# A change to a kernel

A Trainium2 kernel in raw Bass. Each change is traced through the code before it is run; then its result is given, and at the end why.

## The inputs

From the reference program:

~~~python
kernel_name = 'mk_sandwich_d1_jaxref_r4_80e32a'
_drawn_inputs = setup_inputs
def setup_inputs(seed: int=0):
    np.random.seed(seed)
    _w = jnp.asarray
    def _L0_attn_setup():
        import jax, jax.numpy as jnp
        import numpy as np
        EPS = 1e-06
        def _l2_norm(t):
            inv = 1.0 / jnp.linalg.norm(t, ord=2, axis=-2)
            return t * inv[:, None, :]
        key = jax.random.key(seed)
        ks = jax.random.split(key, 8)
        B, C, D = (16, 512, 256)
        s = 1.0 / np.sqrt(D)
        return {'x': jax.random.normal(ks[0], (B, C, D), dtype=jnp.float32), 'Wq': jax.random.normal(ks[1], (D, D), dtype=jnp.float32) * s, 'bq': jnp.zeros((D,), dtype=jnp.float32), 'Wk': jax.random.normal(ks[2], (D, D), dtype=jnp.float32) * s, 'bk': jnp.zeros((D,), dtype=jnp.float32), 'Wv': jax.random.normal(ks[3], (D, D), dtype=jnp.float32) * s, 'bv': jnp.zeros((D,), dtype=jnp.float32), 'gamma': jax.random.normal(ks[4], (1,), dtype=jnp.float32) * 0.1}
    _L0_attn_in = _L0_attn_setup()
    def _L0_ffn_setup():
        import jax, jax.numpy as jnp
        import numpy as np
        B, S, D, E, H, DO = (4, 512, 256, 8, 1024, 256)
        TOP_K = 2
        LN_EPS = 1e-05
        key = jax.random.key(seed)
        ks = jax.random.split(key, 9)
        s = 0.02
        return {'x': jax.random.normal(ks[0], (B, S, D), dtype=jnp.float32), 'W1': jax.random.normal(ks[1], (E, D, H), dtype=jnp.float32) * s, 'b1': jnp.zeros((E, H), dtype=jnp.float32), 'W2': jax.random.normal(ks[2], (E, H, DO), dtype=jnp.float32) * s, 'b2': jnp.zeros((E, DO), dtype=jnp.float32), 'gate_W': jax.random.normal(ks[3], (D, E), dtype=jnp.float32) * s, 'shared_W': jax.random.normal(ks[4], (D, DO), dtype=jnp.float32) * s, 'shared_b': jnp.zeros((DO,), dtype=jnp.float32), 'gamma': jnp.ones((DO,), dtype=jnp.float32), 'beta': jnp.zeros((DO,), dtype=jnp.float32)}
    _L0_ffn_in = _L0_ffn_setup()
    _d = {'L0_attn_x': _L0_attn_in['x'], 'L0_attn_Wq': _L0_attn_in['Wq'], 'L0_attn_bq': _L0_attn_in['bq'], 'L0_attn_Wk': _L0_attn_in['Wk'], 'L0_attn_bk': _L0_attn_in['bk'], 'L0_attn_Wv': _L0_attn_in['Wv'], 'L0_attn_bv': _L0_attn_in['bv'], 'L0_attn_gamma': _L0_attn_in['gamma'], 'L0_ffn_W1': _L0_ffn_in['W1'], 'L0_ffn_b1': _L0_ffn_in['b1'], 'L0_ffn_W2': _L0_ffn_in['W2'], 'L0_ffn_b2': _L0_ffn_in['b2'], 'L0_ffn_gate_W': _L0_ffn_in['gate_W'], 'L0_ffn_shared_W': _L0_ffn_in['shared_W'], 'L0_ffn_shared_b': _L0_ffn_in['shared_b'], 'L0_ffn_gamma': _L0_ffn_in['gamma'], 'L0_ffn_beta': _L0_ffn_in['beta']}
    _x0 = _d['L0_attn_x']
    _d['L0_attn_x'] = jax.random.normal(jax.random.fold_in(jax.random.key(seed), 1), (8, 512, 256), dtype=_x0.dtype)
    del _x0
    return _d
def setup_inputs(seed=0):
    import zlib
    import numpy as np
    out = dict(_drawn_inputs(seed))
    spreads = {'L0_attn_bq': (0.0, 2.0),
     'L0_attn_bk': (0.0, 2.0),
     'L0_attn_bv': (0.0, 2.0),
     'L0_ffn_b1': (0.0, 0.1),
     'L0_ffn_b2': (0.0, 0.1),
     'L0_ffn_shared_b': (0.0, 0.1),
     'L0_ffn_gamma': (1.0, 0.2),
     'L0_ffn_beta': (0.0, 0.1)}
    factors = {'L0_attn_Wq': 34.271, 'L0_attn_Wk': 33.859, 'L0_attn_Wv': 36.575}
    for name, (base, spread) in spreads.items():
        noise = np.random.default_rng([zlib.crc32(name.encode()), seed]).standard_normal(out[name].shape)
        drawn = base * np.exp(spread * noise) if base else spread * noise
        out[name] = jnp.asarray(drawn.astype(out[name].dtype))
    for name, factor in factors.items():
        out[name] = (out[name] * factor).astype(out[name].dtype)
    return out
~~~

## The kernel

This version passes the check below. Parts that the changes do not touch are left out, as marked.

~~~python
from contextlib import ExitStack
import concourse.bass as bass
from concourse import mybir
from concourse.alu_op_type import AluOpType as ALU
ACT = mybir.ActivationFunctionType
AX = mybir.AxisListType
F32 = mybir.dt.float32
F16 = mybir.dt.float16
I32 = mybir.dt.int32
P = 128
EPS_LN = 1e-5
EPS_TAILOR = 1e-6
SX = 2048.0
TOP = 32768.0
ROUTE = 312
PICKS, PLACES = 11, 16
KAPPA = 0.0625
NORMS, TAILOR = 3, 3
SETUP_V = 14
# ... lines 20 to 27 stand in the diff
    T = C // P
    NF = D // P
    NH = H // P
    TOK = B * C
    NG = TOK // P
    NB = 2 * TOK // BT + E - 1
    PAIRS = 2 * TOK
    RB = TOK // BT
    SLOTS = (E * RB + NB - 2 * TOK // BT) * BT
    PAD_COLS = SLOTS // P
    KEPT = 6
    WE = 2 * NF * H + 2 * NH * D
# ... lines 40 to 44 left out
    xf_rows = dram("xf_rows", [TOK, 2 * D], F16)
    u_rows = dram("u_rows", [TOK, D], F32)
    table = dram("table", [SLOTS, 4], I32)
    y_rows = dram("y_rows", [PAIRS + SLOTS, D], F32)
    away = dram("away", [AWAY, P, WE], F16)
    ctx = ExitStack()
    with ctx:
        def sb(name, shape, dt):
            return ctx.enter_context(nc.sbuf_tensor(name, shape, dt))
        def sem(name):
            return ctx.enter_context(nc.semaphore(name))
        W = sb("W", [P, E * WE], F16)
        X = sb("X", [P, NG, D], F32)
        stage = sb("stage", [P, 4096], F32)
        zone = sb("zone", [P, 4096], F32)
        b2b = sb("b2b", [P, E * D], F32)
        lngb = sb("lngb", [P, 2, D], F32)
        ident = sb("ident", [P, P], F16)
        upper = sb("upper", [P, P], F16)
        ones32 = sb("ones32", [P, P], F32)
        row2048 = sb("row2048", [1, P], F16)
# ... lines 66 to 70 left out
        block_at = sb("block_at", [P, NB + 1], I32)
        b1T = sb("b1T", [P, E * NH], F32)
# ... lines 73 to 87 left out
        dn = sb("dn", [P, NF], F32)
        ssq = sb("ssq", [P, 4], F32)
        bnd = sb("bnd", [P, 4], F32)
        scl = sb("scl", [P, 4], F32)
        inv = sb("inv", [P, 4], F32)
        der = sb("der", [P, 4], F32)
        essq = sb("essq", [P, 4], F32)
        ebnd = sb("ebnd", [P, 4], F32)
        escl = sb("escl", [P, 4], F32)
        einv = sb("einv", [P, 4], F32)
# ... lines 98 to 105 stand in the diff
            def __call__(self, shape, dt):
                n = 1
                for s in shape[1:]:
                    n *= s
                words = (n * (2 if dt == F16 else 4) + 3) // 4
                words = (words + 7) // 8 * 8
                for p in self.pools:
                    if p[1] + words <= p[2]:
                        at = p[1]
                        p[1] += words
                        v = p[0][:, at:at + words]
# ... lines 117 to 125 left out
        ones16 = sb("ones16", [P, P], F16)
        bsq = sb("bsq", [P, NH], F32)
        tinit = W[:, (KEPT - 2) * WE:(KEPT - 2) * WE + PAD_COLS * 8].bitcast(I32).rearrange("p (g c) -> p g c", c=4)
        last = W[:, (KEPT - 1) * WE:KEPT * WE].bitcast(F32)
        spare = W[:, KEPT * WE:E * WE].bitcast(F32)
        setup_buf = Carver([(last, 0, WE // 2)])
# ... lines 132 to 135 left out
        b1_n = setup_buf([E * NH, P], F32)
        dump = setup_buf([P, 2 * NF * D], F16)
        inner_buf = Carver([(spare, 0, AWAY * WE // 2)])
# ... lines 139 to 151 left out
        xfhl = outer_buf([P, T, 2, D], F16)
        xfT = outer_buf([P, NF, 2, C], F16)
        sgs = outer_buf([P, NF, 2, DE], F16)
        bias_buf = Carver([(b2b, 0, E * D)])
        u = bias_buf([P, T, DE], F32)
        wv1 = bias_buf([P, NF, DE], F32)
        srow = bias_buf([1, 2, DE], F16)
# ... lines 159 to 162 left out
        both = routing_buf([P, T, E], F16)
# ... lines 164 to 176 left out
        pay = routing_buf([P, T, 2, 4], I32)
        banks = ctx.enter_context(nc.psum_tensor("banks", [P, 8 * 512], F32))
        PS = [banks[:, i * 512:(i + 1) * 512] for i in range(8)]
        GRAM_PS, TURN_PS, SMALL_PS, COS_PS = PS[0], PS[1], PS[2], PS[5]
        AWQ_PS = PS[3].rearrange("p (f d) -> p f d", f=NF)
        AWK_PS = PS[4].rearrange("p (f d) -> p f d", f=NF)
        MIX_PS = banks[:, 3 * 512:5 * 512].rearrange("p (f n) -> p f n", f=NF)
        Z_PS = banks[:, 6 * 512:8 * 512].rearrange("p (t d) -> p t d", t=T)
        SHARED_PS = [PS[0], PS[1]]
        NORM_AT, SUM_AT, COUNT_AT, EXPERT_AT = 0, 2 * NF, 8, 8 + (T + 1) * E
# ... lines 187 to 196 stand in the diff
        tail_done = sem("tail_done")
        stored = sem("stored")
        xf_low_ready = sem("xf_low_ready")
        xf_high_ready = sem("xf_high_ready")
        block_consts = sem("block_consts")
        xb_turned = sem("xb_turned")
        y_ready = sem("y_ready")
        tail_sum = sem("tail_sum")
        row_biases_in = sem("row_biases_in")
        tail_gamma = sem("tail_gamma")
# ... lines 207 to 211 left out
        xb_ready = sem("xb_ready")
        h_act = sem("h_act")
        h_ps = sem("h_ps")
        y_biased = sem("y_biased")
        h_low = sem("h_low")
# ... lines 217 to 220 left out
        h_high = sem("h_high")
# ... lines 222 to 283 left out
        xf_turned = sem("xf_turned")
# ... lines 285 to 330 left out
        def past(count):
            return max(count, 0) if isinstance(count, int) else count
        def settle(eng):
            eng.sem_inc(passed, 1)
# ... lines 335 to 342 left out
        def at(ap, i):
            return ap[i] if isinstance(i, int) else ap[bass.ds(i, 1)].squeeze(0)
        def w1_part(e, k):
            return W[:, bass.ds(e * WE, 2 * NF * H)].rearrange("p (f k n) -> p f k n", f=NF, k=2)[:, :, k, :]
        def w2_part(e, k):
            return W[:, bass.ds(e * WE + 2 * NF * H, 2 * NH * D)].rearrange("p (j k n) -> p j k n", j=NH, k=2)[:, :, k, :]
        def staged(which):
            return stage[:, which * 2048:(which + 1) * 2048].rearrange("p (j n) -> p j n", j=NH if which else NF)
        zr = Carver([(zone, 0, 4096 - ROUTE)])
        block_no = zr([P, NB, E], F32)
        passed_by = zr([P, NB, E], F32)
        over = zr([P, NB], F32)
        first_slot = zr([P, E], F32)
        nblk = zr([P, E], F32)
        nblk_i = zr([P, E], I32)
# ... lines 358 to 368 stand in the diff
        to = tail([P, NG, D], F32)
        def sync_rest(sp):
# ... lines 371 to 403 stand in the diff
                for b in range(n * B // 2, (n + 1) * B // 2):
                    sp.dma_start(tu[:, b * T:(b + 1) * T, :].rearrange("p t d -> p (t d)"), ubv[b]).then_inc(tail_u_in[n], 16)
            yv = y_rows[0:PAIRS, :].rearrange("(b p t k) d -> b p (t k d)", p=P, t=T, k=2)
            def load_y(b):
# ... lines 408 to 415 stand in the diff
            for b in range(2, B):
                load_y(b)
            with sp.Fori(0, B) as b:
                sp.wait_ge(tail_done, b + 1)
                sp.dma_start(at(outrows, b), to_(b).rearrange("p t d -> p (t d)")).then_inc(stored, 16)
            sp.wait_ge(stored, 16 * B)
        def rows(buf, b):
            return buf[:, bass.ds(b * T, T), :]
# ... lines 424 to 465 stand in the diff
                g.tensor_tensor(to_(b), yb[:, :, 0, :], yb[:, :, 1, :], ALU.add).then_inc(tail_sum, 1)
            g.wait_ge(row_biases_in, 32)
            def add_beta(b):
                g.wait_ge(tail_gamma, b + 1)
                g.tensor_tensor(to_(b), to_(b), lngb[:, 1, :].unsqueeze(1).broadcast_to([P, T, D]), ALU.add).then_inc(tail_beta, 1)
            def add_x(b):
                g.wait_ge(last_normed, T * (b + 1))
                g.tensor_tensor(to_(b), to_(b), rows(X, b), ALU.add).then_inc(tail_done, 1)
            def tail_step(s, now, last, old, older):
                if not isinstance(s, int) or s + 1 < B:
# ... lines 476 to 482 left out
        def tail_steps(eng, step):
            for s in range(3):
                step(s, True, s >= 1, s >= 2, False)
            with eng.Fori(3, B - 1) as s:
                step(s, True, True, True, True)
            for s in range(B - 1, B + 3):
                step(s, s < B, s < B + 1, s < B + 2, True)
        def tensor_rest(pe):
            pe.wait_ge(w1_low, E)
# ... lines 492 to 567 stand in the diff
                    a.activation(tu[:, b * T:(b + 1) * T, :], tu[:, b * T:(b + 1) * T, :], ACT.Gelu).then_inc(tail_gelu, 1)
                a.preload_act_table(ACT.Sqrt)
            gelu_shared(0)
            def sd_(which, name, need, b):
                a.wait_ge(need, T * (b + 1))
                settle(a)
                a.activation(sd[:, which, :], mv[:, which, :, 1], ACT.Sqrt, bias=eps[:, 2:3]).then_inc(name, 1)
            def scaled(b, need, value, factor, shift, name):
                a.wait_ge(need, value)
                settle(a)
                for t in range(T):
                    o = to[:, bass.ds(b * T + t, 1), :].rearrange("p a d -> p (a d)")
                    a.activation(o, o, ACT.Identity, bias=shift[:, t:t + 1], scale=factor[:, t:t + 1]).then_inc(name, 1)
            def tail_step(s, now, last, old, older):
# ... lines 582 to 585 left out
                if now:
                    scaled(s, tail_shift, s + 1, cf[:, 0, :], cf[:, 2, :], tail_normed)
                if old:
                    scaled(s - 2, last_shift, 2 * (s - 1), cf[:, 1, :], c3, last_normed)
                if isinstance(s, int) and s == 1:
                    a.preload_act_table(ACT.Gelu)
                    gelu_shared(1)
            tail_steps(a, tail_step)
        def vector_blocks(v):
# ... lines 595 to 600 stand in the diff
            link(v.tensor_copy(nblk, nblk_i))
            link(v.tensor_tensor_scan(bend, one8, nblk, 0.0, ALU.mult, ALU.add))
            link(v.tensor_tensor(passed_by, block_no, bend.unsqueeze(1).broadcast_to([P, NB, E]), ALU.is_ge))
            link(v.tensor_reduce(over, passed_by, AX.X, ALU.add))
            link(v.tensor_scalar(ej_i[:, 0:NB], over, float(E - 1), None, ALU.min))
            link(v.tensor_scalar(nblk, nblk, -1.0, float(RB), ALU.mult, ALU.add))
            link(v.tensor_tensor(passed_by, passed_by, nblk.unsqueeze(1).broadcast_to([P, NB, E]), ALU.mult))
            link(v.tensor_reduce(over, passed_by, AX.X, ALU.add))
            link(v.tensor_tensor(block_at[:, 0:NB], over, block_no[:, :, 0], ALU.add))
            v.tensor_copy(nblk, one8).then_inc(blocks_ready, 1)
# ... lines 611 to 665 stand in the diff
                for t in range(T):
                    v.bn_stats(st[:, which, t, :], to[:, bass.ds(b * T + t, 1), :].rearrange("p a d -> p (a d)")).then_inc(st_name, 1)
                for t in range(T):
                    v.wait_ge(st_name, T * b + t + 1)
                    settle(v)
                    v.bn_aggr(mv[:, which, t, :], st[:, which, t, :]).then_inc(mv_name, 1)
            def enter_tail(b):
                v.wait_ge(tail_gelu, B // 2 if isinstance(b, int) and b < B // 2 else B)
                v.wait_ge(tail_sum, b + 1)
                v.scalar_tensor_tensor(to_(b), rows(tu, b), 0.5, to_(b), ALU.mult, ALU.add).then_inc(tail_out, 1)
# ... lines 676 to 681 left out
            def times_gamma(b):
                v.wait_ge(tail_normed, T * (b + 1))
                v.tensor_tensor(to_(b), to_(b), lngb[:, 0, :].unsqueeze(1).broadcast_to([P, T, D]), ALU.mult).then_inc(tail_gamma, 1)
            def outer_factors(b):
# ... lines 686 to 691 left out
                v.tensor_tensor(c3[:, :], c3[:, :], c2[:, bass.ds(b * T, T)], ALU.add).then_inc(last_shift, 1)
# ... lines 693 to 704 left out
        block = ctx.enter_context(nc.Block())
        xrows = x_in.rearrange("b (p t) d -> b p (t d)", t=T)
        outrows = out.rearrange("b (p t) d -> b p (t d)", t=T)
        xfv = xf_rows.rearrange("(b p t) d -> b p (t d)", p=P, t=T)
        uv = u_rows.rearrange("(b p t) d -> b p t d", p=P, t=T)
        LEAVE = (0, 1, 3, 2)
        def mm3(pe, o, lh, ll, rh, rl, first, last):
            pe.matmul(o, lh, rh, start=first, stop=False)
            pe.matmul(o, lh, rl, start=False, stop=False)
            return pe.matmul(o, ll, rh, start=False, stop=last)
        def tokens(b):
            return b if 0 <= b < B else None
# ... lines 717 to 721 left out
        @block.sync
        def _(sp):
# ... lines 724 to 736 left out
            def put_away(i):
# ... lines 738 to 741 left out
                sp.dma_start(away[i], W[:, slot(i) * WE:(slot(i) + 1) * WE]).then_inc(put[i], 16)
# ... lines 743 to 745 left out
            def store_xf(b):
                sp.wait_ge(xf_high_ready, b + 1)
                sp.wait_ge(xf_low_ready, b + 1)
                sp.dma_start(xfv[b], xfhl.rearrange("p t k d -> p (t k d)")).then_inc(xf_stored, 16)
            load_x(0)
            with nc.allow_non_contiguous_dma(reason="512 single words, once"):
# ... lines 752 to 762 left out
                sp.dma_start(sbias, shared_b.unsqueeze(0)).then_inc(shared_in, 16)
# ... lines 764 to 766 left out
            for b in range(2, B):
                load_x(b)
            sp.wait_ge(padding_set, 2)
            sp.dma_start(table.rearrange("(p g) c -> p (g c)", p=P), tinit.rearrange("p g c -> p (g c)")).then_inc(table_init, 16)
# ... lines 771 to 782 left out
            for s in range(B + 1):
                step(s)
            sp.wait_ge(z_ps, B)
            sp.wait_ge(picked, PICKS * B)
            for i in range(AWAY):
                sp.wait_ge(put[i], 16)
                sp.dma_start(W[:, TURN[i] * WE:(TURN[i] + 1) * WE], away[i]).then_inc(back, 16)
            sp.wait_ge(u_stored, 16 * B)
            sp.wait_ge(mixT_ready, B)
            sp.dma_start(b2b[:, :], b2.rearrange("e d -> (e d)").partition_broadcast(P)).then_inc(b2_in, 16)
# ... lines 793 to 795 left out
        @block.gpsimd
        def _(g):
# ... lines 798 to 807 left out
            g.memset(ident[:, :], 0.0).then_inc(ident16_set, 1)
# ... lines 809 to 816 left out
            g.affine_select(out=ident[:, :], in_=ident[:, :], compare_op=ALU.not_equal, fill=1.0, base=0,
# ... lines 818 to 831 left out
            def over_experts(link, out, src, op):
                link(g.tensor_tensor(four, src[:, :, 0:4], src[:, :, 4:8], op))
                link(g.tensor_tensor(two, four[:, :, 0:2], four[:, :, 2:4], op))
                link(g.tensor_tensor(out, two[:, :, 0], two[:, :, 1], op))
            def place(b):
# ... lines 837 to 839 left out
                settle(g)
                link = chain(g, placed, PLACES * b)
                link(g.tensor_tensor(rank, counts[:, 0:T * E].rearrange("p (t e) -> p t e", e=E), place_of.unsqueeze(1).broadcast_to([P, T, E]), ALU.add))
# ... lines 843 to 855 left out
            def write_slots(b):
# ... lines 857 to 859 left out
                for t in range(T):
                    for k in range(2):
                        g.indirect_dma_start(out=table, out_offset=bass.IndirectOffsetOnAxis(ap=slot_i[:, k, t:t + 1], axis=0),
                                             in_=pay[:, t, k, :], in_offset=None).then_inc(table_set, 16)
# ... lines 864 to 868 left out
        def _(pe):
            pe.wait_ge(identity_set, 2)
            pe.wait_ge(wqk_shifted, 1)
            for f in range(NF):
                for j in range(2 * NF):
                    mm = pe.transpose(MIX_PS[:, f, j * P:(j + 1) * P], wqk_n[:, j, f * P:(f + 1) * P], ident32)
            mm.then_inc(wqk_turned, 1)
            pe.wait_ge(ones_set, 2)
            def grams(b):
                pe.wait_ge(xs_ready, T * (b + 1))
                pe.wait_ge(gram_ready, b)
                pe.wait_ge(u_ready, past(T * (b - 2)))
                for i in range(NF):
                    for t in range(T):
                        mm = pe.matmul(GRAM_PS[:, i * D:(i + 1) * D], xs[:, t, i * P:(i + 1) * P], xs[:, t, :], start=(t == 0), stop=(t == T - 1))
                mm.then_inc(gram_ps, 1)
            def turn_x(b, f):
                pe.wait_ge(xs_ready, T * (b + 1))
                pe.wait_ge(xT_ready, NF * b + f)
                if f == 0:
                    pe.wait_ge(u_ready, past(T * (b - 2) + 3))
                for t in range(T):
                    mm = pe.transpose(TURN_PS[:, t * P:(t + 1) * P], xs[:, t, f * P:(f + 1) * P], ident32)
                mm.then_inc(x_turned, 1)
            def weigh(b):
# ... lines 894 to 897 left out
                for k, (o, name) in enumerate(((AWQ_PS, awq_ps), (AWK_PS, awk_ps))):
                    for i in range(NF):
                        for l in range(NF):
                            mm = pe.matmul(o[:, i, :], gram[:, l, i * P:(i + 1) * P], wqkT[:, l, k * D:(k + 1) * D], start=(l == 0), stop=(l == NF - 1))
                    mm.then_inc(name, 1)
            def column_norms(b):
# ... lines 904 to 910 left out
                for c in range(NF):
                    for l in range(NF):
                        mm = pe.matmul(SMALL_PS[:, SUM_AT + c:SUM_AT + c + 1], uq[:, l, c * P:(c + 1) * P], ones32[:, 0:1], start=(l == 0), stop=(l == NF - 1))
                mm.then_inc(norms_ps, 1)
            def cosines(b):
                pe.wait_ge(uq_ready, b + 1)
                pe.wait_ge(mixT_ready, b)
                for l in range(NF):
                    for f in range(NF):
                        mm = pe.matmul(COS_PS[:, l * D:(l + 1) * D], wqkT[:, f, D + l * P:D + (l + 1) * P], uq[:, f, :], start=(f == 0), stop=(f == NF - 1))
                mm.then_inc(cosines_ps, 1)
            def mix(b):
                pe.wait_ge(cosines_ready, NF * (b + 1))
                pe.wait_ge(vsum_ready, 1)
                for n in range(NF):
                    for l in range(NF):
                        mm = pe.matmul(MIX_PS[:, n, 0:D + 1], gk[:, l, n * P:(n + 1) * P], wv1[:, l, 0:D + 1], start=(l == 0), stop=(l == NF - 1))
                mm.then_inc(mix_ps, 1)
            def turn_mix(b):
                pe.wait_ge(mix_scaled, NF * (b + 1))
                pe.wait_ge(mixT_ready, b)
                for f in range(NF):
                    for n in range(NF):
                        mm = pe.transpose(COS_PS[:, f * D + n * P:f * D + (n + 1) * P], ymix[:, n, f * P:(f + 1) * P], ident32)
                mm.then_inc(mix_turned, 1)
            def attend(b):
# ... lines 937 to 939 left out
                for t in range(T):
                    for f in range(NF):
                        mm = pe.matmul(Z_PS[:, t, :], xT[b % 2][:, f, t * P:(t + 1) * P], mixT[:, f, :], start=(f == 0), stop=(f == NF - 1))
                mm.then_inc(z_ps, 1)
            def turn_xf(b, f):
                pe.wait_ge(xf_high_ready, b + 1)
                pe.wait_ge(xf_low_ready, b + 1)
                pe.wait_ge(u_ready, T * b)
                if f:
                    pe.wait_ge(gram_ready, min(b + 3, B))
                else:
                    pe.wait_ge(xT_ready, NF * min(b + 2, B))
                bank = (TURN_PS, GRAM_PS)[f].bitcast(F16)
                for t in range(T):
                    for k in range(2):
                        mm = pe.transpose(bank[:, (k * T + t) * P:(k * T + t + 1) * P], xfhl[:, t, k, f * P:(f + 1) * P], ident[:, :])
                mm.then_inc(xf_turned, 1)
            def shared(b, n):
# ... lines 958 to 966 left out
                for k in range(2):
                    mm = pe.matmul(o, row2048[:, :], srow[:, k, :], start=False, stop=(k == 1))
                mm.then_inc(shared_ps, 1)
            def sums(b, i, s):
                pe.wait_ge(small_ready, s)
                pe.wait_ge(norm_steps, NORMS * min(s, B))
                if i is not None:
                    pe.wait_ge(w1_squares, 2 * (i + 1))
                    pe.wait_ge(w2_squares, i + 1)
                    mm = pe.matmul(SMALL_PS[:, EXPERT_AT:EXPERT_AT + 3], ones32[:, :], essq[:, 0:3], start=True, stop=True)
                if b is not None:
# ... lines 978 to 984 left out
                    for n in range(T):
                        mm = pe.matmul(o, ones16[:, :], both[:, n, :], start=(n == 0), stop=(n == T - 1))
                mm.then_inc(small_ps, 1)
# ... lines 988 to 1018 left out
            for l in range(NF):
                mm = pe.matmul(COS_PS[:, 0:D], ones32[:, :], wv1[:, l, 0:D], start=(l == 0), stop=(l == NF - 1))
            mm.then_inc(wv_sums_ps, 1)
# ... lines 1022 to 1024 left out
            pe.transpose(Z_PS[:, 0, 0:E * NH], b1_n, ident32[0:E * NH, 0:E * NH]).then_inc(b1_turned, 1)
# ... lines 1026 to 1037 left out
        def _(a):
            a.wait_ge(eps_set, 2)
            a.preload_act_table(ACT.Sqrt)
            def spread(which, name, need, epsc, scale):
                a.wait_ge(need[0], need[1])
                settle(a)
                a.activation(sd[:, which, :], mv[:, which, :, 1], ACT.Sqrt, bias=eps[:, epsc:epsc + 1], scale=scale).then_inc(name, 1)
# ... lines 1045 to 1049 left out
            def xT_out(b, f):
                a.wait_ge(x_turned, NF * b + f + 1)
                a.wait_ge(z_ps, past(b - 1))
# ... lines 1053 to 1066 left out
            def cosines_out(b):
# ... lines 1068 to 1071 left out
                for l in range(NF):
                    a.activation(gk[:, l, :], COS_PS[:, l * D:(l + 1) * D], ACT.Copy, scale=rk[:, NF + l:NF + l + 1]).then_inc(cosines_ready, 1)
            def mix_scale(b):
# ... lines 1075 to 1077 left out
                for n in range(NF):
                    a.activation(ymix[:, n, :], ymix[:, n, :], ACT.Copy, scale=dn[:, n:n + 1]).then_inc(mix_scaled, 1)
            def xf_high(b):
                a.wait_ge(xf_ready, T * (b + 1))
                a.wait_ge(xf_turned, 2 * b)
                a.wait_ge(xf_stored, 16 * b)
                settle(a)
                a.activation(xfhl[:, :, 0, :], xf, ACT.Copy).then_inc(xf_high_ready, 1)
            def xfT_out(b):
                a.wait_ge(xf_turned, 2 * b + 2)
                a.wait_ge(shared_ps, T * b)
                settle(a)
                a.activation(xfT[:, 0, :, :].rearrange("p k c -> p (k c)"), TURN_PS.bitcast(F16), ACT.Copy).then_inc(xfT_first, 1)
            def shared_out(b, n):
# ... lines 1092 to 1096 left out
                a.activation(u[:, t, :], SHARED_PS[t % 2][:, 0:DE], ACT.Copy, scale=der[:, 0:1]).then_inc(u_ready, 1)
            def second_weight(b):
# ... lines 1099 to 1102 left out
                a.activation(second, gap, ACT.Exp, scale=der[:, 1:2]).then_inc(second_ready, 1)
# ... lines 1104 to 1114 left out
            def w1_square(i):
# ... lines 1116 to 1123 left out
                a.activation(bsq[:, :], b1T[:, TURN[i] * NH:(TURN[i] + 1) * NH], ACT.Square, accum_out=essq[:, 2:3]).then_inc(w1_squares, 1)
# ... lines 1125 to 1129 left out
            def expert_scales(i):
# ... lines 1131 to 1134 left out
                a.activation(escl[:, 0:3], ebnd[:, 0:3], ACT.Sqrt, scale=TOP * TOP).then_inc(expert_roots, 1)
            def w1_highs(i):
# ... lines 1137 to 1139 left out
                a.activation(w1_part(slot(i), 0), staged(0), ACT.Copy, scale=escl[:, 0:1]).then_inc(w1_high, 1)
            def w2_highs(i):
# ... lines 1142 to 1144 left out
                a.activation(w2_part(slot(i), 0), staged(1), ACT.Copy, scale=escl[:, 1:2]).then_inc(w2_high, 1)
# ... lines 1146 to 1203 left out
            a.activation(scl[:, 0:2], bnd[:, 0:2], ACT.Sqrt, scale=TOP * TOP).then_inc(setup_roots, 1)
            a.wait_ge(setup_steps, 11)
            a.activation(sgs[:, :, 0, 0:D], sh_n, ACT.Copy, scale=scl[:, 0:1]).then_inc(shared_high, 1)
            a.activation(sgs[:, :, 0, D:DE], gate_n, ACT.Copy, scale=scl[:, 1:2]).then_inc(shared_high, 1)
            a.wait_ge(row_set_once, 2)
            a.activation(srow[:, 0, 0:D], sbias, ACT.Copy, scale=scl[0:1, 0:1]).then_inc(shared_high, 1)
            a.wait_ge(b1_turned, 1)
            a.activation(b1T[:, :], Z_PS[:, 0, 0:E * NH], ACT.Copy).then_inc(b1_ready, 1)
# ... lines 1212 to 1217 left out
        def _(v):
            def stats(which, b, src, src_ready, st_name, mv_name):
                for t in range(T):
                    for n, c in src_ready(t):
                        v.wait_ge(n, past(c))
                    v.bn_stats(st[:, which, t, :], src(t)).then_inc(st_name, 1)
# ... lines 1224 to 1228 left out
            def enter(b):
# ... lines 1230 to 1232 left out
                v.scalar_tensor_tensor(mid[:, :], sd[:, 0, :], -KAPPA, mv[:, 0, :, 0], ALU.mult, ALU.add).then_inc(enter_factor, 1)
# ... lines 1234 to 1259 left out
            def mix_out(b):
# ... lines 1261 to 1263 left out
                for n in range(NF):
                    v.scalar_tensor_tensor(ymix[:, n, :], MIX_PS[:, n, 0:D], gq[:, n:n + 1], vsum, ALU.mult, ALU.add).then_inc(mixed, 1)
            def mixT_out(b):
                v.wait_ge(mix_turned, b + 1)
                v.wait_ge(z_ps, b)
                v.tensor_tensor(mixT, COS_PS.rearrange("p (f d) -> p f d", f=NF), ident2, ALU.add).then_inc(mixT_ready, 1)
            def attended(b):
                stats(1, b, lambda t: Z_PS[:, t, :], lambda t: [(z_ps, b + 1)], z_stats_t, z_mean)
            def residual(b):
# ... lines 1273 to 1276 left out
                for t in range(T):
                    x = X[:, b * T + t, :]
                    v.scalar_tensor_tensor(x, Z_PS[:, t, :], cf[:, 1, t:t + 1], x, ALU.mult, ALU.add).then_inc(x1_ready, 1)
            def x1_stats(b):
                stats(2, b, lambda t: X[:, b * T + t, :], lambda t: [(x1_ready, T * b + t + 1)], x1_stats_t, x1_mean)
            def leave(b):
# ... lines 1283 to 1286 left out
                v.wait_ge(xf_high_ready, b)
                v.wait_ge(xf_low_ready, b)
                for t in range(T):
                    v.tensor_scalar(xf[:, t, :], X[:, b * T + t, :], mv[:, 2, t, 0:1], cf[:, 2, t:t + 1], ALU.subtract, ALU.mult).then_inc(xf_ready, 1)
            def xf_low(b):
                v.wait_ge(xf_high_ready, b + 1)
                v.wait_ge(xf_ready, T * (b + 1))
                v.tensor_tensor(xfhl[:, :, 1, :], xf, xfhl[:, :, 0, :], ALU.subtract).then_inc(xf_low_ready, 1)
            def xfT_out(b):
                v.wait_ge(xf_turned, 2 * b + 1)
                v.wait_ge(shared_ps, T * b)
                v.tensor_copy(xfT[:, 1, :, :].rearrange("p k c -> p (k c)"), GRAM_PS.bitcast(F16)).then_inc(xfT_second, 1)
            def wide(x):
                return x.unsqueeze(2).broadcast_to([P, T, E])
            def pick_experts(b):
# ... lines 1302 to 1315 left out
                v.tensor_tensor(both, pick[0], pick[1], ALU.add).then_inc(both_ready, 1)
                v.tensor_tensor(gap, best[1], best[0], ALU.subtract).then_inc(gap_ready, 1)
            def shares(b):
                v.wait_ge(second_ready, b + 1)
                v.wait_ge(placed, PLACES * b)
                v.tensor_scalar(total, second, 1.0, None, ALU.add).then_inc(total_ready, 1)
# ... lines 1322 to 1390 left out
            for j, (n, w, need) in enumerate(((2 * NF, wqk_n, (wqk_in, 64)), (NF, wv1[:, :, 0:D], (wv_in, 16)))):
# ... lines 1392 to 1397 left out
                v.tensor_tensor(w, w, wsum[:, at_].unsqueeze(2).broadcast_to([P, n, D]), ALU.add).then_inc((wqk_shifted, wv_shifted)[j], 1)
# ... lines 1399 to 1441 left out
~~~

## The check

Each version is built for the chip and then run in the instruction-level simulator with its race detector on. The run must end, and the outputs must be finite and agree with the reference within bounds. A version can fail by a data race, a semaphore race, a deadlock, NaN or inf, wrong values, a read of memory that it has not written, or a refusal by the build. The simulator fills memory that was never written with NaN and refuses most reads of bytes that still belong to an earlier tile.

## Change 1, to the kernel above

~~~diff
--- before.py
+++ after.py
@@ -20,8 +20,8 @@
 EV_BOUNDS, EV = 4, 9
 EXP_MASK = 0x7F800000
 EXP_FLIP = float(0x7F000000)
-BT = 256
-HALVES = BT // P
+BT = 128
+ROWS, GATHERS = 8, 4
 def sandwich(nc, x_in, Wq, bq, Wk, bk, Wv, bv, gam, W1, b1, W2, b2, gate_W, shared_W, shared_b, lng, lnb, out):
     B, C, D = x_in.shape
     E, _, H = W1.shape
@@ -98,8 +98,7 @@
         tab = sb("tab", [P, 3, E], F32)
         slot_i = sb("slot_i", [P, 2, T], I32)
         ej_i = sb("ej_i", [P, NB + 1], I32)
-        tb = sb("tb", [P, 2, HALVES, 4], I32)
-        tsc = sb("tsc", [P, 2, HALVES, 4], I32)
+        tb = sb("tb", [P, ROWS, 4], I32)
         class Carver:
             def __init__(self, pools):
                 self.pools = [list(p) for p in pools]
@@ -187,10 +186,9 @@
         blocks_ready = sem("blocks_ready")
         table_set = sem("table_set")
         xf_stored = sem("xf_stored")
-        gathered = [sem(f"gathered{k}") for k in range(2)]
-        rows_wanted_in = [sem(f"rows_wanted_in{k}") for k in range(2)]
+        gathered = [sem(f"gathered{k}") for k in range(GATHERS)]
+        rows_in = [sem(f"rows_in{k}") for k in range(ROWS)]
         y_stored = [sem(f"y_stored{k}") for k in range(2)]
-        places_in = [sem(f"places_in{k}") for k in range(2)]
         y_ps = sem("y_ps")
         tail_u_in = [sem(f"tail_u_in{k}") for k in range(2)]
         tail_y_in = sem("tail_y_in")
@@ -358,11 +356,14 @@
         bend = zr([P, E], F32)
         one8 = zr([P, E], F32)
         zf = Carver([(zone, 0, 4096)])
-        xg = zf([P, 2 * HALVES, 2 * D], F16)
-        xbT = zf([P, 2 * NF * 2, BT], F16)
-        h32 = zf([P, 2, 2 * BT], F32)
-        y32 = zf([P, 2 * HALVES, D], F32)
-        hhl = stage[:, :].bitcast(F16).rearrange("p (q j k n) -> p q j k n", q=2, j=NH, k=2)
+        xg = zf([P, GATHERS, 2 * D], F16)
+        xbT = zf([P, 2, 2 * NF * BT], F16)
+        h32 = zf([P, 2, 4 * BT], F32)
+        y32 = zf([P, 2, D], F32)
+        hhl = stage[:, 0:2 * NH * BT].bitcast(F16).rearrange("p (q j k n) -> p q j k n", q=2, j=NH, k=2)
+        HALVES_PS = [[PS[0], PS[1]], [PS[2], PS[3]]]
+        ROWS_PS = [PS[4], PS[7]]
+        Y_PS = [PS[5], PS[6]]
         tail = Carver([(W[:, :].bitcast(F32), 0, E * WE // 2)])
         tu = tail([P, NG, D], F32)
         ty = tail([P, NG, 2, D], F32)
@@ -371,33 +372,14 @@
             sp.wait_ge(blocks_ready, 1)
             sp.wait_ge(table_set, 16 * 2 * NG)
             sp.wait_ge(xf_stored, 16 * B)
-            tv = table.rearrange("(j h p) c -> j p h c", p=P, h=HALVES)
-            def block_in_table(j):
-                return sp.value_load(block_at[0:1, bass.ds(j, 1)], min_val=0, max_val=SLOTS // BT - 1)
-            def load_tb(j, q, n):
-                block = block_in_table(j)
-                sp.wait_ge(gathered[q], 16 * HALVES * n)
-                sp.dma_start(tb[:, q, :, :], at(tv, block)).then_inc(rows_wanted_in[q], 16)
-            def load_ts(j, q, n):
-                block = block_in_table(j)
-                sp.wait_ge(y_stored[q], 16 * HALVES * n)
-                sp.dma_start(tsc[:, q, :, :], at(tv, block)).then_inc(places_in[q], 16)
-            load_tb(0, 0, 0)
-            load_tb(1, 1, 0)
-            load_ts(0, 0, 0)
-            load_ts(1, 1, 0)
-            load_tb(2, 0, 1)
-            load_tb(3, 1, 1)
-            load_ts(2, 0, 1)
-            with sp.Fori(1, (NB - 3) // 2) as i:
-                load_tb(2 * i + 2, 0, i + 1)
-                load_ts(2 * i + 1, 1, i)
-                load_tb(2 * i + 3, 1, i + 1)
-                load_ts(2 * i + 2, 0, i + 1)
-            i = (NB - 3) // 2
-            load_tb(2 * i + 2, 0, i + 1)
-            load_ts(2 * i + 1, 1, i)
-            load_ts(2 * i + 2, 0, i + 1)
+            tv = table.rearrange("(j p) c -> j p c", p=P)
+            def load_rows(j):
+                unit = sp.value_load(block_at[0:1, j:j + 1], min_val=0, max_val=SLOTS // BT - 1)
+                if j >= ROWS:
+                    sp.wait_ge(y_stored[j % 2], 16 * ((j - ROWS) // 2 + 1))
+                sp.dma_start(tb[:, j % ROWS, :], at(tv, unit)).then_inc(rows_in[j % ROWS], 16)
+            for j in range(NB):
+                load_rows(j)
             sp.wait_ge(y_ps, NB)
             ubv = u_rows.rearrange("(b p t) d -> b p (t d)", p=P, t=T)
             def load_u(n):
@@ -408,8 +390,8 @@
                 sp.wait_ge(tail_y_in, 16 * b)
                 sp.dma_start(ty[:, b * T:(b + 1) * T, :, :].rearrange("p t k d -> p (t k d)"), yv[b]).then_inc(tail_y_in, 16)
             load_u(0)
-            sp.wait_ge(y_stored[0], 16 * HALVES * ((NB + 1) // 2))
-            sp.wait_ge(y_stored[1], 16 * HALVES * (NB // 2))
+            sp.wait_ge(y_stored[0], 16 * ((NB + 1) // 2))
+            sp.wait_ge(y_stored[1], 16 * (NB // 2))
             load_y(0)
             load_y(1)
             load_u(1)
@@ -424,42 +406,31 @@
         def to_(b):
             return rows(to, b)
         def gpsimd_rest(g):
-            g.wait_ge(xf_low_ready, B)
-            g.wait_ge(xf_high_ready, B)
+            g.wait_ge(xf_stored, 16 * B)
+            g.wait_ge(xf_turned, 2 * B)
             g.iota(block_no, [[1, NB], [0, E]], base=0, channel_multiplier=0, allow_small_or_imprecise_dtypes=True).then_inc(block_consts, 1)
             g.iota(first_slot, [[TOK, E]], base=0, channel_multiplier=0, allow_small_or_imprecise_dtypes=True).then_inc(block_consts, 1)
             g.memset(one8, 1.0).then_inc(block_consts, 1)
             g.wait_ge(table_set, 16 * 2 * NG)
             g.wait_ge(xf_stored, 16 * B)
-            def gather(j, q, n):
-                g.wait_ge(rows_wanted_in[q], 16 * (n + 1))
-                g.wait_ge(xb_turned, past(j - 1))
+            def gather(j):
+                g.wait_ge(rows_in[j % ROWS], 16 * (j // ROWS + 1))
+                if j >= GATHERS:
+                    g.wait_ge(xb_turned, j - GATHERS + 1)
                 settle(g)
-                for h in range(HALVES):
-                    g.indirect_dma_start(out=xg[:, q * HALVES + h, :], out_offset=None, in_=xf_rows,
-                                         in_offset=bass.IndirectOffsetOnAxis(ap=tb[:, q, h, 0:1], axis=0)).then_inc(gathered[q], 16)
-            def scatter(j, q):
-                g.wait_ge(y_ready, HALVES * (j + 1))
+                g.indirect_dma_start(out=xg[:, j % GATHERS, :], out_offset=None, in_=xf_rows,
+                                     in_offset=bass.IndirectOffsetOnAxis(ap=tb[:, j % ROWS, 0:1], axis=0)).then_inc(gathered[j % GATHERS], 16)
+            def scatter(j):
+                g.wait_ge(y_ready, j + 1)
                 settle(g)
-                for h in range(HALVES):
-                    g.indirect_dma_start(out=y_rows, out_offset=bass.IndirectOffsetOnAxis(ap=tsc[:, q, h, 1:2], axis=0),
-                                         in_=y32[:, q * HALVES + h, :], in_offset=None).then_inc(y_stored[q], 16)
-            gather(0, 0, 0)
-            gather(1, 1, 0)
-            gather(2, 0, 1)
-            gather(3, 1, 1)
-            scatter(0, 0)
-            gather(4, 0, 2)
-            scatter(1, 1)
-            with g.Fori(2, (NB - 1) // 2) as i:
-                gather(2 * i + 1, 1, i)
-                scatter(2 * i - 2, 0)
-                gather(2 * i + 2, 0, i + 1)
-                scatter(2 * i - 1, 1)
-            i = (NB - 1) // 2
-            scatter(2 * i - 2, 0)
-            scatter(2 * i - 1, 1)
-            scatter(2 * i, 0)
+                g.indirect_dma_start(out=y_rows, out_offset=bass.IndirectOffsetOnAxis(ap=tb[:, j % ROWS, 1:2], axis=0),
+                                     in_=y32[:, j % 2, :], in_offset=None).then_inc(y_stored[j % 2], 16)
+            for j in range(3):
+                gather(j)
+            for j in range(NB):
+                if j + 3 < NB:
+                    gather(j + 3)
+                scatter(j)
             def add_pairs(b):
                 g.wait_ge(tail_y_in, 16 * (b + 1))
                 yb = ty[:, bass.ds(b * T, T), :, :]
@@ -492,76 +463,61 @@
             pe.wait_ge(w2_low, E)
             pe.wait_ge(back, 16 * AWAY)
             pe.wait_ge(blocks_ready, 1)
-            def turn(j, q, n):
-                pe.wait_ge(gathered[q], 16 * HALVES * (n + 1))
-                pe.wait_ge(xb_ready, j)
+            def turn(j):
+                pe.wait_ge(gathered[j % GATHERS], 16 * (j // GATHERS + 1))
+                if j >= 2:
+                    pe.wait_ge(xb_ready, j - 1)
                 for f in range(NF):
                     for k in range(2):
-                        for h in range(HALVES):
-                            at0 = ((f * 2 + k) * HALVES + h) * P
-                            mm = pe.transpose(PS[4][:, :].bitcast(F16)[:, at0:at0 + P],
-                                              xg[:, q * HALVES + h, k * D + f * P:k * D + (f + 1) * P], ident[:, :])
+                        at0 = (f * 2 + k) * P
+                        mm = pe.transpose(ROWS_PS[j % 2].bitcast(F16)[:, at0:at0 + P], xg[:, j % GATHERS, k * D + f * P:k * D + (f + 1) * P], ident[:, :])
                 mm.then_inc(xb_turned, 1)
-            def up(j, q):
-                e = pe.value_load(ej_i[0:1, bass.ds(j, 1)], min_val=0, max_val=E - 1)
+            def up(j):
+                e = pe.value_load(ej_i[0:1, j:j + 1], min_val=0, max_val=E - 1)
                 pe.wait_ge(xb_ready, j + 1)
-                for m in range(NH // 2):
-                    pe.wait_ge(h_act, past(NH * (j - 1) + 2 * m + 2))
-                    for r in range(2):
+                for half in range(2):
+                    if j >= 2:
+                        pe.wait_ge(h_act, NH * (j - 2) + 4 * half + 4)
+                    for m in range(4 * half, 4 * half + 4):
                         for f in range(NF):
-                            ws = [W[:, bass.ds(e * WE + (f * 2 + k) * H + (2 * m + r) * P, P)] for k in range(2)]
-                            xs_ = [xbT[:, (q * NF + f) * 2 + k, :] for k in range(2)]
-                            mm = mm3(pe, PS[m][:, r * BT:(r + 1) * BT], ws[0], ws[1], xs_[0], xs_[1], f == 0, f == NF - 1)
+                            ws = [W[:, bass.ds(e * WE + (f * 2 + k) * H + m * P, P)] for k in range(2)]
+                            xs_ = [xbT[:, j % 2, (f * 2 + k) * BT:(f * 2 + k + 1) * BT] for k in range(2)]
+                            mm = mm3(pe, HALVES_PS[j % 2][half][:, (m % 4) * BT:(m % 4 + 1) * BT], ws[0], ws[1], xs_[0], xs_[1], f == 0, f == NF - 1)
                     mm.then_inc(h_ps, 1)
-            def down(j, q):
-                e = pe.value_load(ej_i[0:1, bass.ds(j, 1)], min_val=0, max_val=E - 1)
-                pe.wait_ge(y_biased, past(j - 1))
-                for h in range(HALVES):
-                    for m in range(NH):
-                        if h == 0 and m % 2 == 0:
-                            pe.wait_ge(h_low, NH // 2 * j + m // 2 + 1)
-                        ws = [W[:, bass.ds(e * WE + 2 * NF * H + (m * 2 + k) * D, D)] for k in range(2)]
-                        mm = mm3(pe, PS[5 + q][:, h * D:(h + 1) * D], hhl[:, q, m, 0, h * P:(h + 1) * P], hhl[:, q, m, 1, h * P:(h + 1) * P],
-                                 ws[0], ws[1], m == 0, m == NH - 1)
+            def down(j):
+                e = pe.value_load(ej_i[0:1, j:j + 1], min_val=0, max_val=E - 1)
+                if j >= 2:
+                    pe.wait_ge(y_biased, j - 1)
+                for m in range(NH):
+                    if m % 4 == 0:
+                        pe.wait_ge(h_low, 2 * j + m // 4 + 1)
+                    ws = [W[:, bass.ds(e * WE + 2 * NF * H + (m * 2 + k) * D, D)] for k in range(2)]
+                    mm = mm3(pe, Y_PS[j % 2][:, 0:D], hhl[:, j % 2, m, 0, :], hhl[:, j % 2, m, 1, :], ws[0], ws[1], m == 0, m == NH - 1)
                 mm.then_inc(y_ps, 1)
-            turn(0, 0, 0)
-            up(0, 0)
-            turn(1, 1, 0)
-            up(1, 1)
-            turn(2, 0, 1)
-            down(0, 0)
-            up(2, 0)
-            turn(3, 1, 1)
-            down(1, 1)
-            with pe.Fori(2, (NB - 1) // 2) as i:
-                up(2 * i - 1, 1)
-                turn(2 * i, 0, i)
-                down(2 * i - 2, 0)
-                up(2 * i, 0)
-                turn(2 * i + 1, 1, i)
-                down(2 * i - 1, 1)
-            i = (NB - 1) // 2
-            up(2 * i - 1, 1)
-            turn(2 * i, 0, i)
-            down(2 * i - 2, 0)
-            up(2 * i, 0)
-            down(2 * i - 1, 1)
-            down(2 * i, 0)
+            turn(0)
+            up(0)
+            turn(1)
+            for j in range(1, NB):
+                up(j)
+                if j + 1 < NB:
+                    turn(j + 1)
+                down(j - 1)
+            down(NB - 1)
         def scalar_rest(a):
             a.wait_ge(blocks_ready, 1)
             a.preload_act_table(ACT.Gelu)
-            def gelu(j, q):
-                e = a.value_load(ej_i[0:1, bass.ds(j, 1)], min_val=0, max_val=E - 1)
-                for m in range(NH // 2):
-                    a.wait_ge(h_ps, NH // 2 * j + m + 1)
-                    a.wait_ge(h_low, past(NH // 2 * j + m - 1))
-                    for r in range(2):
-                        settle(a)
-                        a.activation(h32[:, m % 2, r * BT:(r + 1) * BT], PS[m][:, r * BT:(r + 1) * BT], ACT.Gelu,
-                                     bias=b1T[:, bass.ds(e * NH + 2 * m + r, 1)], scale=tab[:, 0, bass.ds(e, 1)]).then_inc(h_act, 1)
-            gelu(0, 0)
-            with a.Fori(1, NB) as j:
-                gelu(j, 0)
+            def gelu(j):
+                e = a.value_load(ej_i[0:1, j:j + 1], min_val=0, max_val=E - 1)
+                for half in range(2):
+                    a.wait_ge(h_ps, 2 * j + half + 1)
+                    if j:
+                        a.wait_ge(h_low, 2 * (j - 1) + half + 1)
+                    settle(a)
+                    for m in range(4):
+                        a.activation(h32[:, half, m * BT:(m + 1) * BT], HALVES_PS[j % 2][half][:, m * BT:(m + 1) * BT], ACT.Gelu,
+                                     bias=b1T[:, bass.ds(e * NH + 4 * half + m, 1)], scale=tab[:, 0, bass.ds(e, 1)]).then_inc(h_act, 1)
+            for j in range(NB):
+                gelu(j)
             def gelu_shared(n):
                 a.wait_ge(tail_u_in[n], 16 * B // 2)
                 for b in range(n * B // 2, (n + 1) * B // 2):
@@ -595,6 +551,7 @@
             link = chain(v, block_steps, 0)
             v.wait_ge(placed, PLACES * B)
             v.wait_ge(block_consts, 3)
+            v.wait_ge(xf_stored, 16 * B)
             link(v.tensor_tensor(nblk, place_of, first_slot, ALU.subtract))
             link(v.tensor_scalar(nblk_i, nblk, float(BT - 1), None, ALU.add))
             link(v.tensor_scalar(nblk_i, nblk_i, BT.bit_length() - 1, None, ALU.arith_shift_right))
@@ -611,55 +568,41 @@
         def vector_rest(v):
             v.wait_ge(b2_in, 16)
             v.wait_ge(row_biases_in, 32)
-            def split(j, q):
-                e = v.value_load(ej_i[0:1, bass.ds(j, 1)], min_val=0, max_val=E - 1)
-                v.wait_ge(y_ps, past(j - 1))
-                for m in range(NH // 2):
-                    v.wait_ge(h_act, NH * j + 2 * m + 2)
-                    o = [hhl[:, q, 2 * m:2 * m + 2, k, :] for k in range(2)]
-                    src = h32[:, m % 2, :].rearrange("p (r n) -> p r n", r=2)
+            def split(j):
+                e = v.value_load(ej_i[0:1, j:j + 1], min_val=0, max_val=E - 1)
+                if j >= 2:
+                    v.wait_ge(y_ps, j - 1)
+                for half in range(2):
+                    v.wait_ge(h_act, NH * j + 4 * half + 4)
+                    o = [hhl[:, j % 2, 4 * half:4 * half + 4, k, :] for k in range(2)]
+                    src = h32[:, half, :].rearrange("p (m n) -> p m n", m=4)
                     v.tensor_scalar(o[0], src, tab[:, 1, bass.ds(e, 1)], None, ALU.mult).then_inc(h_high, 1)
-                    v.wait_ge(h_high, NH // 2 * j + m + 1)
+                    v.wait_ge(h_high, 2 * j + half + 1)
                     v.scalar_tensor_tensor(o[1], src, tab[:, 1, bass.ds(e, 1)], o[0], ALU.mult, ALU.subtract).then_inc(h_low, 1)
-            def turned_block(j, q):
+            def turned_rows(j):
                 v.wait_ge(xb_turned, j + 1)
-                v.wait_ge(h_ps, past(NH // 2 * (j - 1)))
-                v.tensor_copy(xbT[:, q * NF * 2:(q + 1) * NF * 2, :].rearrange("p a n -> p (a n)"), PS[4][:, :].bitcast(F16)).then_inc(xb_ready, 1)
-            def result(j, q, n):
-                e = v.value_load(ej_i[0:1, bass.ds(j, 1)], min_val=0, max_val=E - 1)
+                if j >= 2:
+                    v.wait_ge(h_ps, 2 * (j - 1))
+                v.tensor_copy(xbT[:, j % 2, :], ROWS_PS[j % 2].bitcast(F16)[:, 0:2 * NF * BT]).then_inc(xb_ready, 1)
+            def result(j):
+                e = v.value_load(ej_i[0:1, j:j + 1], min_val=0, max_val=E - 1)
                 v.wait_ge(y_ps, j + 1)
-                v.wait_ge(y_stored[q], 16 * HALVES * n)
-                yq = y32[:, q * HALVES:(q + 1) * HALVES, :]
-                v.scalar_tensor_tensor(yq, PS[5 + q][:, :].rearrange("p (h d) -> p h d", h=HALVES), tab[:, 2, bass.ds(e, 1)],
-                                       b2b[:, bass.ds(e * D, D)].unsqueeze(1).broadcast_to([P, HALVES, D]), ALU.mult, ALU.add).then_inc(y_biased, 1)
+                if j >= 2:
+                    v.wait_ge(y_stored[j % 2], 16 * (j // 2))
+                v.scalar_tensor_tensor(y32[:, j % 2, :], Y_PS[j % 2][:, 0:D], tab[:, 2, bass.ds(e, 1)],
+                                       b2b[:, bass.ds(e * D, D)], ALU.mult, ALU.add).then_inc(y_biased, 1)
                 v.wait_ge(y_biased, j + 1)
-                v.wait_ge(places_in[q], 16 * (n + 1))
-                for h in range(HALVES):
-                    v.tensor_scalar(y32[:, q * HALVES + h, :], y32[:, q * HALVES + h, :], tsc[:, q, h, 2:3].bitcast(F32), None,
-                                    ALU.mult).then_inc(y_ready, 1)
-            turned_block(0, 0)
-            split(0, 0)
-            turned_block(1, 1)
-            split(1, 1)
-            turned_block(2, 0)
-            result(0, 0, 0)
-            split(2, 0)
-            turned_block(3, 1)
-            result(1, 1, 0)
-            with v.Fori(2, (NB - 1) // 2) as i:
-                split(2 * i - 1, 1)
-                turned_block(2 * i, 0)
-                result(2 * i - 2, 0, i - 1)
-                split(2 * i, 0)
-                turned_block(2 * i + 1, 1)
-                result(2 * i - 1, 1, i - 1)
-            i = (NB - 1) // 2
-            split(2 * i - 1, 1)
-            turned_block(2 * i, 0)
-            result(2 * i - 2, 0, i - 1)
-            split(2 * i, 0)
-            result(2 * i - 1, 1, i - 1)
-            result(2 * i, 0, i)
+                v.wait_ge(rows_in[j % ROWS], 16 * (j // ROWS + 1))
+                v.tensor_scalar(y32[:, j % 2, :], y32[:, j % 2, :], tb[:, j % ROWS, 2:3].bitcast(F32), None, ALU.mult).then_inc(y_ready, 1)
+            turned_rows(0)
+            turned_rows(1)
+            for j in range(NB):
+                split(j)
+                if j + 2 < NB:
+                    turned_rows(j + 2)
+                if j >= 1:
+                    result(j - 1)
+            result(NB - 1)
             def tstats(which, b, need, value, st_name, mv_name):
                 v.wait_ge(need, value)
                 settle(v)
~~~

### Trace

1. Hunks in order.
- Constants: BT becomes 128, HALVES goes, and ROWS=8 and GATHERS=4 come in.
- `tb` becomes [P,8,4] and `tsc` goes.
- Semaphores: gathered×4 and rows_in×8 come in, places_in goes, y_stored stays ×2.
- Zone and stage views: xbT, y32 and hhl are resized. The bank lists are HALVES_PS (0,1 / 2,3), ROWS_PS (4,7) and Y_PS (5,6).
- Sync: `load_rows` for every j, and new final y_stored values.
- GpSimd: different opening waits, and unrolled gather and scatter.
- PE, scalar and vector: unrolled turn/up/down, gelu, and split/turned_rows/result.
- vector_blocks: one added wait on xf_stored.

2. Sizes. B=8, C=512, TOK=4096, PAIRS=8192. NB = 64+7 = 71 and RB = 32. SLOTS = (256+7)·128 = 33664, and PAD_COLS = 263. `tinit` takes 2104 of WE = 8192 f16 columns. It fits.

3. Block numbers. Each expert needs at most 32 blocks, since a token picks an expert once. The used total lies between 64 and 71, so 71 trips cover it. A surplus block gets j + 256 − total, at most 70+256−64 = 262. The load bound is SLOTS//BT−1 = 262. The shift is `BT.bit_length() - 1` = 7, matching the +127. `"(j p) c -> j p c"` gives slot j·128+p, which agrees with first_slot steps of 4096 = 32 blocks.

4. Setup space in the zone, in words: block_no 0–568, passed_by 568–1136, over up to 1208, first_slot 1208, nblk 1216, nblk_i 1224, bend 1232, one8 1240–1248. This is under 4096−312 = 3784. With NB=39 the same set ended near 704, so words 704–1248 are new ground. Could they hold something still being read? The placement lines 139–151 are left out. If the tenants are xf and xfhl, xfhl has two readers, the store DMA and the PE. `g.wait_ge(xf_stored, 16 * B)` and `g.wait_ge(xf_turned, 2 * B)` cover both. The dropped waits on xf_low_ready and xf_high_ready follow from the second, because `turn_xf` waits on both at b+1. Vector writes come after block_consts 3, so they inherit this. The printed lines show no fault.

5. Working space in the zone: xg is 4·512 f16 = 1024 words (0–1024), xbT 512 (to 1536), h32 1024 (to 2560), y32 512 (to 3072). hhl needs 2·8·2·128 = 4096 f16, and `stage[:, 0:2*NH*BT]` is 2048 words, which is exactly that. The first gather overwrites block_no. It needs rows_in, which sync raises only after blocks_ready. turned_rows(0) overwrites nblk and one8. It waits on xb_turned, and the PE had waited on blocks_ready, so the last copy has completed.

6. SBUF total. W 131072, X 32768, stage and zone 16384 each, b2b 8192 and lngb 2048 make 206848 bytes, with many small tensors left out, so the total cannot be formed. Growth is 128 bytes each for ej_i and block_at. tb plus tsc was 64+64 bytes and tb is now 128. The net is 256 bytes, a small residual risk.

7. tb ring. load_rows(8) waits y_stored[0] ≥ 16, scatter(0). load_rows(9) waits y_stored[1] ≥ 16. load_rows(70) waits y_stored[0] ≥ 16·32, scatter(62). Scatter(j) follows y_ready j+1, so both the vector read of column 2 and the gather read of column 0 precede the refill. The scatter's own index read is covered by its completion count.

8. Can two DMAs in flight share a semaphore, as the Trainium skill's DMA page warns? gathered[0]: gather(4) waits xb_turned 1, after the PE saw gather(0) at 16. y_stored[0]: scatter(2) needs result(2), which waits y_stored[0] ≥ 16. rows_in[0]: load 8 follows scatter 0. None overlaps.

9. Data slots. gather(j) waits xb_turned j−3, so block j−4 is turned out of its slot. turned_rows(j) waits h_ps 2(j−1), the end of up(j−2). split(j) waits y_ps j−1, down(j−2). gelu(j) waits h_low 2(j−1)+half+1, the reader of that h32 half. result(j) waits y_stored[j%2] 16·(j//2): 16 at j=2, 560 at j=70, the scatters of the even blocks 0..68. All counts match their producers: h_ps and h_low 2 per block, h_act 8, y_ready 1.

10. PSUM. Each half of up(j) fills one bank with four 128-column groups one after another. Each group ends before the next `start`, so cleared bits harm nothing. The first write needs h_act 8(j−2)+4half+4, all four reads of that bank. turn(j) waits xb_ready j−1, and down(j) waits y_biased j−1. Other engines therefore read only the banks the PE is not writing.

11. First entry to the banks: up(0) has no h_act wait, and scalar once read banks 0 and 1 in `shared_out`. up(0) waits xb_ready 1. Vector reaches that after b2_in, which sync issues after u_stored 16·B, after u_ready. That closes it. Bank 7, earlier Z_PS, is entered by turn(1), behind up(0); vector's reads of it came before its blocks work.

12. Deadlock, first trips. PE: turn 0, up 0, turn 1, up 1, turn 2, down 0, up 2, turn 3, down 1. Vector: rows 0, rows 1, split 0, rows 2, split 1, rows 3, result 0. rows 3 needs turn(3), which needs gather(3), issued before scatter(0). up(2) needs rows 2 and the gelus of block 0, and down(0) needs split 0. All are available.

13. Middle trip, vector at 31: split(31), rows(33), result(30). turn(33) sits after down(31−1) and up(32). down(30) needs split(30) and y_biased 29, result(28). up(32) needs rows(32) and h_act of block 30. gather(33) is issued before scatter(30) and needs xb_turned 30 and load 33, behind scatter(25). No cycle. Last: split(70), result(69), result(70) against up(70), down(69), down(70). Final totals are (71+1)//2 = 36 and 35 scatters, as sync waits.

14. Operands. Transposes are 128×128 f16 into even, aligned runs. down takes hhl [P,128] as stationary and W [P,256] as moving, giving [128,256]. result has one PSUM tensor, SBUF scalars and b2b. split views are [P,4,128] on both sides. Indirect offsets are [P,1]. All agree in shape and engine.

15. Unrolling. value_load now runs 142 times each on the PE and vector, and 71 on sync and scalar, where loops had about 14. Would registers run out? The Trainium skill does not say how a builder frees them. It remains an open build risk.

16. Weighing: no race, cycle or miscount was found. The riskiest new access is the refill of the shared `tb` slot, closed by `sp.wait_ge(y_stored[j % 2], 16 * ((j - ROWS) // 2 + 1))`. The unseen zone placement, SBUF total and register count are what remains. The forecast is a pass.

Verdict before the run: it passes the check (chance of passing: 77 in 100).

### Result

The version passed the check. It also gave the right result on a Trainium2 chip.

## Why change 1 passed

A near version failed with a data race:

~~~text
RaceCondition: Single-core race (core 0)
WRITE(zone) without proper synchronization with prior op READ(zone) that updates xf_stored to 128, but this WRITE only waited on xf_stored >= 112. The prior op is SDMA packets on HWDGE queue of SP (qSPDynamicHW) engines 0,1,2,3,4,5,6,7,8,9,10,11,12,13,14,15 (#54 on engine 0).
Prior Instruction I-194 :  SP DMACopy wait:S[xf_low_ready]>=8 out=[dt.float16@xf_rows_set+1835008:[[2048, 128], [1, 2048]]] in=[dt.float16@zone_set+2048:[[8192, 128], [1, 2048]]] queue=qSPDynamicHW mode=Copy oob_is_err=True cce_op=AluOpType.bypass single_packet=False ant_dge_precooked=True  update:S[xf_stored]+=16
[cut]
~~~

From that version to this one:

~~~diff
--- before.py
+++ after.py
@@ -407,6 +407,6 @@
             return rows(to, b)
         def gpsimd_rest(g):
-            g.wait_ge(xf_low_ready, B)
-            g.wait_ge(xf_high_ready, B)
+            g.wait_ge(xf_stored, 16 * B)
+            g.wait_ge(xf_turned, 2 * B)
             g.iota(block_no, [[1, NB], [0, E]], base=0, channel_multiplier=0, allow_small_or_imprecise_dtypes=True).then_inc(block_consts, 1)
             g.iota(first_slot, [[TOK, E]], base=0, channel_multiplier=0, allow_small_or_imprecise_dtypes=True).then_inc(block_consts, 1)
~~~

The likely weak place is the setup scratch in `zone`. With NB = 71, block_no and passed_by take 568 words each, so first_slot starts at word 1208 and one8 ends at 1248. With NB = 39 everything ended at 704.

The near version's message gives the other tenant: the store read starts at `zone_set+2048` in f16 elements, length 2048, which is words 1024 to 2048. That is the last `xfhl` store, batch 7 (offset 1835008 = 7·512·512). The old scratch stopped short of it, and the new scratch does not.

The near version waited on `xf_low_ready` and `xf_high_ready`. These show that `xfhl` is written, not that its store has read it. `xf_high(7)` waits on `xf_stored` 16·7 = 112, which matches the message's ">= 112". The writer is not named. It is likely the first_slot iota or the one8 memset on GpSimd, because Vector's passed_by write already has its own `v.wait_ge(xf_stored, 16 * B)`.

In this version `g.wait_ge(xf_stored, 16 * B)` reaches 128 before both GpSimd writes. `g.wait_ge(xf_turned, 2 * B)` covers the PE's reads of the same bytes and, through `turn_xf`, keeps the two dropped waits. No run shows whether that wait alone is needed (not run). The rule, from code and message: a buffer whose writes its readers have waited for is free once the engine that overwrites it has waited for the completion signal of every reader.

The trace in hindsight. The forecast was right. Step 4 decided it: it noticed that words 704 to 1248 were new ground and named the store and the PE as readers of `xfhl`. Its "xfhl has two readers" is false: Vector's `xf_low` also reads the high half. That read is covered, since `turn_xf` waits on `xf_low_ready`. Its placement was a guess over left-out lines, which the message's offset now confirms for `xfhl`.

Step 15 is false in one count: "sync and scalar, where loops had about 14". Sync had 14, but scalar had 2, `gelu(0, 0)` and one in its loop.

Step 16 named the `tb` refill as riskiest. That refill is ordered, but the near failure lay in the zone scratch.

Steps 6 and 15 left the SBUF total and registers open, and the passing build settles both. Step 11 rested partly on left-out lines for the `u_stored` chain and Vector's early reads of bank 7.

To carry over. When a smaller block size raises a count that sizes scratch in a shared zone, recompute where each scratch tensor ends. Wherever it newly reaches an older buffer, wait for every reader of that buffer, its DMA store included, not only for its writer's semaphore.
